# A change to a kernel

A Trainium2 kernel in raw Bass. Each change is traced through the code before it is run; then its result is given, and at the end why.

## The inputs

The reference program's inputs, by name, type and shape:

~~~text
L0_attn_x: float32 [2, 2048, 128]
L0_attn_wq: float32 [128, 128]
L0_attn_bq: float32 [128]
L0_attn_wk: float32 [128, 128]
L0_attn_bk: float32 [128]
L0_attn_wv: float32 [128, 128]
L0_attn_bv: float32 [128]
L0_ffn_router_w: float32 [128, 8]
L0_ffn_router_b: float32 [8]
L0_ffn_expert_w: float32 [8, 128, 128]
L0_ffn_expert_b: float32 [8, 128]
L1_attn_ln1_g: float32 [128]
L1_attn_ln1_b: float32 [128]
L1_attn_ln2_g: float32 [128]
L1_attn_ln2_b: float32 [128]
L1_attn_rms_in_w: float32 [128]
L1_attn_Wq: float32 [128, 128]
L1_attn_Wk: float32 [128, 128]
L1_attn_Wv: float32 [128, 256]
L1_attn_conv_q_w: float32 [128, 4]
L1_attn_conv_k_w: float32 [128, 4]
L1_attn_conv_v_w: float32 [256, 4]
L1_attn_Wa: float32 [128, 4]
L1_attn_dt_bias: float32 [4]
L1_attn_A_log: float32 [4]
L1_attn_Wb: float32 [128, 4]
L1_attn_Wg: float32 [128, 256]
L1_attn_o_norm_w: float32 [64]
L1_attn_Wo: float32 [256, 128]
L1_attn_W2: float32 [128, 128]
L1_attn_b2: float32 [128]
L1_ffn_gate_w: float32 [128, 8]
L1_ffn_gate_b: float32 [8]
L1_ffn_w1: float32 [8, 128, 512]
L1_ffn_b1: float32 [8, 512]
L1_ffn_w2: float32 [8, 512, 128]
L1_ffn_b2: float32 [8, 128]
~~~

## The kernel

This version passes the check below. Parts that the changes do not touch are left out, as marked.

~~~python
import concourse.bass as bass
from concourse import mybir
from contextlib import ExitStack
F32 = mybir.dt.float32
F32R = mybir.dt.float32r
ALU = mybir.AluOpType
ACT = mybir.ActivationFunctionType
AX = mybir.AxisListType
P = 128
B, S, D = 2, 2048, 128
TILES = B * S // P
GT = 4
GROUPS = TILES // GT
GW = GT * P
E = 8
F = 512
FC = F // P
LN_EPS = 1e-5
def wait_alone(eng, passed, sem, value):
    eng.wait_ge(sem, value)
    eng.sem_inc(passed, 1)
class Semaphores:
    def __init__(self, ctx, nc, name):
        self.nc, self.name, self.held, self.stack = nc, name, [], ExitStack()
        ctx.callback(self.clear)
# ... lines 26 to 40 left out
class Chain:
    def __init__(self, eng, sem, passed=None):
        self.eng, self.sem, self.base, self.n, self.outer = eng, sem, 0, 0, []
        self.passed = passed
    def turn(self, i, per):
        self.outer.append((self.base, self.n, per))
        self.base, self.n = self.base + self.n + i * per, 0
    def leave(self, count):
        base, n, per = self.outer.pop()
        assert self.n == per, ("links in a pass", self.n, per)
        self.base, self.n = base, n + count * per
# ... lines 52 to 55 left out
    def link(self, ins):
        self.eng.wait_ge(self.sem, self.mark(ins))
    def link_alone(self, ins):
        wait_alone(self.eng, self.passed, self.sem, self.mark(ins))
class Front:
    def __init__(self, ctx, sem, nc, name, X, ident, neg_half, banks, psum, passed):
        self.passed = passed
        self.nc, self.X, self.ident, self.neg_half = nc, X, ident, neg_half
        self.banks, self.psum = banks, psum
        sb = lambda n, s, dt=F32: ctx.enter_context(nc.sbuf_tensor(f"{name}_{n}", s, dt))
        self.stats = sb("stats", [P, GT, 6])
        self.mv = sb("mean_var", [P, GT, 2])
        self.veps = sb("var_eps", [P, GT])
        self.rstd = sb("rstd", [P, GT])
        self.xn = sb("xn", [P, GT, D])
        self.var_ready = sem("var_ready")
        self.veps_ready = sem("veps_ready")
        self.rstd_ready = sem("rstd_ready")
        self.xn_ready = sem("xn_ready")
        self.xt_ready = sem("xt_ready")
        self.high_ready = sem("high_ready")
        self.low_ready = sem("low_ready")
    def rows(self, g):
        return self.X[:, bass.ts(g, GT), :]
    def vector_stats(self, dve, chain, g):
        nc, x = self.nc, self.rows(g)
        for t in range(GT):
            ins = nc.vector.bn_stats(self.stats[:, t, :], x[:, t, :])
        chain.link_alone(ins)
        for t in range(GT):
            ins = nc.vector.bn_aggr(self.mv[:, t, :], self.stats[:, t, :])
        ins.then_inc(self.var_ready, 1)
    def gpsimd_rstd(self, pool, g):
        nc = self.nc
        wait_alone(pool, self.passed, self.var_ready, g + 1)
        nc.gpsimd.tensor_scalar(self.veps[:], self.mv[:, :, 1], LN_EPS, None, ALU.add)\
            .then_inc(self.veps_ready, 1)
        wait_alone(pool, self.passed, self.veps_ready, g + 1)
        nc.gpsimd.tensor_tensor(self.rstd[:], self.veps[:], self.neg_half[:], ALU.pow)\
            .then_inc(self.rstd_ready, 1)
    def vector_normalize(self, dve, g, first=False):
        nc, x = self.nc, self.rows(g)
        dve.wait_ge(self.rstd_ready, g + 1)
        if not first:
            dve.wait_ge(self.xt_ready, g)
        for t in range(GT):
            ins = nc.vector.tensor_scalar(self.xn[:, t, :], x[:, t, :], self.mv[:, t, 0:1],
                                          self.rstd[:, t:t + 1], ALU.subtract, ALU.mult)
        ins.then_inc(self.xn_ready, 1)
    def tensor_transpose(self, pe, g, par):
        pe.wait_ge(self.xn_ready, g + 1)
        for t in range(GT):
            ins = self.nc.tensor.transpose(self.psum[:, self.banks[par], t * P:(t + 1) * P],
                                           self.xn[:, t, :], self.ident[:])
        ins.then_inc(self.xt_ready, 1)
    def scalar_high(self, act, g, par, high):
        act.wait_ge(self.xt_ready, g + 1)
        self.nc.scalar.activation(high, self.psum[:, self.banks[par], :], ACT.Copy)\
            .then_inc(self.high_ready, 1)
    def vector_low(self, dve, g, par, high, low):
        dve.wait_ge(self.high_ready, g + 1)
        self.nc.vector.tensor_tensor(low, self.psum[:, self.banks[par], :], high.bitcast(F32),
                                     ALU.subtract).then_inc(self.low_ready, 1)
def three_products(pe_nc, out, left, right, start=True, stop=True, skip=False):
    (lh, ll), (rh, rl) = left, right
    for n, (a, b) in enumerate(((lh, rh), (lh, rl), (ll, rh))):
        ins = pe_nc.tensor.matmul(out, a, b, start=(start and n == 0), stop=(stop and n == 2),
                                  skip_group_check=skip)
    return ins
def first_mixture(nc, name, X, ident, neg_half, psum, W, first_wait):
    with ExitStack() as ctx:
        sb = lambda n, s, dt=F32: ctx.enter_context(nc.sbuf_tensor(f"{name}_{n}", s, dt))
        sem = Semaphores(ctx, nc, name)
        fr = Front(ctx, sem, nc, name, X, ident, neg_half, (0, 1), psum, W.passed)
        xh, xl = sb("xh", [P, 2, GW], F32R), sb("xl", [P, 2, GW], F32R)
        lg, ex, eq = sb("logits", [P, GT, E]), sb("exps", [P, GT, E]), sb("eq", [P, GT, E])
# ... lines 132 to 134 left out
        LOGITS, CT, OUT = 2, 3, (4, 6)
        dve_chain = sem("dve_chain")
        logits_ready, shifted_ready, exp_ready = sem("logits_ready"), sem("shifted_ready"), sem("exp_ready")
# ... lines 138 to 176 left out
        with nc.Block() as block:
# ... lines 178 to 229 left out
            def _(pe):
                def route(g, par):
                    pe.wait_ge(fr.low_ready, g + 1)
                    for t in range(GT):
                        tok = slice(t * P, (t + 1) * P)
# ... lines 235 to 237 left out
                def experts(g, par, t, first=False):
                    tok = slice(t * P, (t + 1) * P)
                    if not (first and t < 2):
                        pe.wait_ge(experts_used, g * GT + t - 1)
                    for half in range(2):
                        cols = slice(half * 4 * D, (half + 1) * 4 * D)
# ... lines 244 to 254 left out
                def bias(g):
# ... lines 256 to 280 left out
def attention(nc, name, X, ident, neg_half, psum, W):
    SCALE = float(D) ** -0.5
# ... lines 283 to 285 left out
    with ExitStack() as ctx:
        sb = lambda n, s, dt=F32: ctx.enter_context(nc.sbuf_tensor(f"{name}_{n}", s, dt))
        sem = Semaphores(ctx, nc, name)
        fr = Front(ctx, sem, nc, name, X, ident, neg_half, (0, 1), psum, W.passed)
        xh, xl = sb("xh", [P, GW], F32R), sb("xl", [P, GW], F32R)
# ... lines 291 to 301 left out
        dve_chain = sem("dve_chain")
# ... lines 303 to 308 left out
        with nc.Block() as block:
# ... lines 310 to 365 left out
            def _(pool):
                def stage(i, j, par):
                    cols = bass.ts(j, P)
                    nc.gpsimd.tensor_copy(qsh[:, par, :], qh[:, cols])
                    nc.gpsimd.tensor_copy(qsl[:, par, :], ql[:, cols]).then_inc(staged, 1)
                with pool.Fori(0, B) as b:
                    with pool.Fori(0, GB) as j:
# ... lines 373 to 376 left out
                        nc.gpsimd.tensor_tensor(vl[:, tiles, :], v32[:], vh[:, tiles, :].bitcast(F32),
                                                ALU.subtract).then_inc(vl_ready, 1)
# ... lines 379 to 387 left out
            def _(act):
                def project(g, cols, tiles):
# ... lines 390 to 396 left out
                    nc.scalar.activation(vh[:, tiles, :], v32[:], ACT.Copy).then_inc(vh_ready, 1)
                def exps(i, par, c):
                    act.wait_ge(nbias_ready, i + 1)
                    nc.scalar.activation(prob[:, c * 512:(c + 1) * 512], psum[:, c, :], ACT.Exp,
                                         bias=nbias[:, par:par + 1], scale=SCALE,
                                         accum_out=rsum[:, par, c:c + 1]).then_inc(exp_ready, 1)
                def high(i, c):
                    act.wait_ge(pt_ready, i * NC + c + 1)
                    nc.scalar.activation(ph[:, c % 2, :], psum[:, TB[c % 2], :], ACT.Copy)\
                        .then_inc(ph_ready, 1)
# ... lines 407 to 427 left out
            def _(pe):
                def project(g):
                    fr.tensor_transpose(pe, g, 0)
                    pe.wait_ge(fr.low_ready, g + 1)
                    three_products(nc, psum[:, KB, :], (W.wkh[:], W.wkl[:]), (xh[:], xl[:])).then_inc(k_ready, 1)
                    three_products(nc, psum[:, QB, :], (W.wqh[:], W.wql[:]), (xh[:], xl[:])).then_inc(q_ready, 1)
                    for t in range(GT):
                        tok = slice(t * P, (t + 1) * P)
                        ins = three_products(nc, psum[:, VB, tok], (xh[:, tok], xl[:, tok]), (W.wvh[:], W.wvl[:]))
# ... lines 437 to 440 left out
                def scores(i, par, first=False):
                    pe.wait_ge(staged, i + 1)
                    for c in range(NC):
                        if not first:
                            pe.wait_ge(exp_ready, (i - 1) * NC + c + 1)
                        cols = slice(c * 512, (c + 1) * 512)
                        three_products(nc, psum[:, c, :], (qsh[:, par, :], qsl[:, par, :]),
                                       (kh[:, cols], kl[:, cols])).then_inc(scores_ready, 1)
                def turn(i, c):
                    pe.wait_ge(exp_ready, i * NC + c + 1)
                    for k in range(4):
                        cols = slice((c * 4 + k) * P, (c * 4 + k + 1) * P)
                        ins = nc.tensor.transpose(psum[:, TB[c % 2], k * P:(k + 1) * P], prob[:, cols], ident[:])
                    ins.then_inc(pt_ready, 1)
                def weigh(i, par, c):
                    pe.wait_ge(pl_ready, i * NC + c + 1)
                    for k in range(4):
                        tok = slice(k * P, (k + 1) * P)
                        ins = three_products(nc, psum[:, OB[par], 0:D], (ph[:, c % 2, tok], pl[:, c % 2, tok]),
# ... lines 460 to 463 left out
                def outputs(i, par):
                    turn(i, 0)
                    turn(i, 1)
                    weigh(i, par, 0)
                    turn(i, 2)
                    weigh(i, par, 1)
                    turn(i, 3)
                    weigh(i, par, 2)
                    weigh(i, par, 3)
                with pe.Fori(0, B) as b:
                    with pe.Fori(0, GB) as j:
                        project(b * GB + j)
                    pe.wait_ge(vl_ready, b * GB + GB)
                    scores(b * QT, 0, first=True)
                    with pe.Fori(0, QT // 2 - 1) as j:
                        for par in range(2):
                            scores(b * QT + j * 2 + par + 1, 1 - par)
                            outputs(b * QT + j * 2 + par, par)
# ... lines 482 to 519 stand in the diff
                chain = Chain(dve, dve_chain, W.passed)
                def vector_first(mask):
# ... lines 522 to 537 stand in the diff
                chain.link(nc.vector.tensor_tensor(one[:], lg[:], bc(top[:]), ALU.is_equal))
                vector_first(one)
                chain.link(nc.vector.scalar_tensor_tensor(tmp[:], one[:], -3e38, lg[:], ALU.mult, ALU.add))
                chain.link(nc.vector.tensor_reduce(top[:], tmp[:], AX.X, ALU.max))
                chain.link(nc.vector.tensor_tensor(two[:], tmp[:], bc(top[:]), ALU.is_equal))
                vector_first(two)
                chain.link(nc.vector.tensor_tensor(one[:], one[:], two[:], ALU.add))
                dve.wait_ge(exp_ready, 1)
                chain.link(nc.vector.tensor_tensor(one[:], one[:], ex[:], ALU.mult))
                chain.link(nc.vector.tensor_reduce(tot[:], one[:], AX.X, ALU.add))
                chain.link(nc.vector.reciprocal(top[:], tot[:]))
                nc.vector.scalar_tensor_tensor(coef[:], one[:], 0.5, bc(top[:]), ALU.mult, ALU.mult)\
                    .then_inc(coef_ready, 1)
                for g in range(GROUPS):
                    dve.wait_ge(bias_ready, g + 1)
                    x = fr.rows(g)
                    nc.vector.tensor_tensor(x, psum[:, 4 + g % 4, :].rearrange("p (t d) -> p t d", d=D), x, ALU.add)\
# ... lines 555 to 660 stand in the diff
                                              coef[:, n * TILES // 2:(n + 1) * TILES // 2, :]
                                              .rearrange("p t e -> p (t e)"), ident[:])
                ins.then_inc(ct_ready, 1)
                pe.wait_ge(coefT_ready, 1)
                pe.wait_ge(b2_loaded, TILES // 2 * 16)
                for g in range(GROUPS):
                    if g >= 4:
                        pe.wait_ge(bias_used, g - 3)
                    n, q = g // 4, g % 4
# ... lines 670 to 709 stand in the diff
KEY, VAL = H * KD, H * VD
CONV = 4
RMS_EPS = 1e-6
NQ = TILES * H
def row_stats(nc, eng, chain, stats, mv, src):
    for t in range(GT):
        ins = nc.vector.bn_stats(stats[:, t, :], src[:, t, :])
    chain.link_alone(ins)
    for t in range(GT):
        ins = nc.vector.bn_aggr(mv[:, t, :], stats[:, t, :])
    return ins
def inverse_root(nc, pool, passed, sem, count, out, src, tmp, scale, eps, power):
    nc.gpsimd.tensor_scalar(tmp, src, scale, eps, ALU.mult, ALU.add).then_inc(sem, 1)
    wait_alone(pool, passed, sem, count + 1)
    nc.gpsimd.tensor_tensor(out, tmp, power, ALU.pow).then_inc(sem, 1)
def delta_inputs(nc, X, ident, neg_half, psum, W, M):
    with ExitStack() as ctx:
        sb = lambda n, s, dt=F32: ctx.enter_context(nc.sbuf_tensor(f"in_{n}", s, dt))
        sem = Semaphores(ctx, nc, "in")
        stats, mv = sb("stats", [P, GT, 6]), sb("mv", [P, GT, 2])
# ... lines 730 to 732 left out
        hT = sb("hT", [P, GW])
        cv = sb("cv", [P, 4, GW + CONV - 1])
        acc, th = sb("acc", [P, 4, GW]), sb("th", [P, 4, GW])
        sg = sb("sg", [P, GT, VAL])
        sq2, ss2, rq, rqt = sb("sq2", [P, 2, GW]), sb("ss2", [P, 32]), sb("rq", [P, 32]), sb("rqt", [P, 32])
        fac, nh32 = sb("fac", [P, 32]), sb("nh32", [P, 32])
        dve_chain, pool_chain, act_chain = sem("dve_chain"), sem("pool_chain"), sem("act_chain")
        mv_ready, r1_ready, r2_ready, y_ready, ss_ready, r3_ready, h_ready = (
            sem(n) for n in ("mv_ready", "r1_ready", "r2_ready", "y_ready", "ss_ready", "r3_ready", "h_ready"))
# ... lines 742 to 751 left out
        with nc.Block() as block:
            @block.vector
            def _(dve):
                chain = Chain(dve, dve_chain, W.passed)
                dve.wait_ge(wloaded, 16 * M.n_loads)
                with dve.Fori(0, B) as b:
                    chain.turn(b, 1 + (GROUPS // B) * 15)
                    chain.link_alone(nc.vector.memset(cv[:, :, GW:GW + CONV - 1], 0.0))
                    with dve.Fori(0, GROUPS // B) as j:
                        chain.turn(j, 15)
                        g = b * (GROUPS // B) + j
                        x, rows = X[:, bass.ts(g, GT), :], bass.ts(g, GT)
                        row_stats(nc, dve, chain, stats, mv, x).then_inc(mv_ready, 1)
# ... lines 765 to 771 left out
                        row_stats(nc, dve, chain, stats, mv, h0).then_inc(mv_ready, 1)
# ... lines 773 to 778 left out
                        nc.vector.tensor_tensor(y[:], y[:], tiles4(M.ln1b[:]), ALU.add).then_inc(y_ready, 1)
# ... lines 780 to 782 left out
                        ins.then_inc(h_ready, 1)
                        nc.vector.tensor_copy(cv[:, :, 0:CONV - 1], cv[:, :, GW:GW + CONV - 1]).then_inc(halo_ready, 1)
# ... lines 785 to 793 left out
                        for c in range(4):
                            dve.wait_ge(th_ready, g * 4 + c + 1)
                            nc.vector.scalar_tensor_tensor(th[:, c, :], th[:, c, :], 1.0, acc[:, c, :],
                                                           ALU.add, ALU.mult).then_inc(s2_ready, 1)
# ... lines 798 to 875 left out
            def _(pe):
                with pe.Fori(0, GROUPS) as g:
# ... lines 878 to 893 left out
                    for t in range(GT):
                        tok = slice(t * P, (t + 1) * P)
# ... lines 896 to 905 left out
def delta_decays(nc, psum, M):
    with ExitStack() as ctx:
        sb = lambda n, s, dt=F32: ctx.enter_context(nc.sbuf_tensor(f"dec_{n}", s, dt))
        sem = Semaphores(ctx, nc, "dec")
# ... lines 910 to 913 left out
        dve_chain, act_ready, na_ready, pe_ready, g_ready, tot_ready = (
            sem(n) for n in ("dve_chain", "act_ready", "na_ready", "pe_ready", "g_ready", "tot_ready"))
        flat = lambda t: t[:].rearrange("p t h -> p (t h)")
# ... lines 917 to 962 left out
def delta_scan(nc, ident, psum, M):
    with ExitStack() as ctx:
        sb = lambda n, s, dt=F32: ctx.enter_context(nc.sbuf_tensor(f"sc_{n}", s, dt))
        sem = Semaphores(ctx, nc, "sc")
# ... lines 967 to 973 left out
        T, TT, X = sb("T", [P, U, 32]), sb("TT", [P, U, 32]), sb("X", [P, U, 32])
# ... lines 975 to 980 left out
        dve_chain = sem("dve_chain")
# ... lines 982 to 989 left out
        XB, YB = 0, 1
# ... lines 991 to 1000 left out
        with nc.Block() as block:
# ... lines 1002 to 1119 left out
            def _(pe):
# ... lines 1121 to 1128 left out
                with pe.Fori(0, STEPS) as i:
# ... lines 1130 to 1141 left out
                    for bb in range(B):
                        for h in range(H):
                            rows = slice(32 * h, 32 * h + 32)
# ... lines 1145 to 1156 left out
                    for u in range(U):
                        for n in (0, 2):
                            top, low = slice(32 * n, 32 * n + 32), slice(32 * n + 32, 32 * n + 64)
# ... lines 1160 to 1165 left out
                    for u in range(U):
                        for n in (0, 2):
                            top, low = slice(32 * n, 32 * n + 32), slice(32 * n + 32, 32 * n + 64)
# ... lines 1169 to 1195 left out
                    for bb in range(B):
                        mm(psum[:, 6, bb * VAL:(bb + 1) * VAL], T4[:, bb, 3, :], Sd[:, bb, :], start=(bb == 0), stop=False,
                           skip_group_check=True)
# ... lines 1199 to 1203 left out
                    for bb in range(B):
                        for h in range(H):
                            cols = slice(bb * VAL + h * VD, bb * VAL + (h + 1) * VD)
# ... lines 1207 to 1211 left out
def delta_outputs(nc, X, ident, neg_half, psum, W, M):
    with ExitStack() as ctx:
        sb = lambda n, s, dt=F32: ctx.enter_context(nc.sbuf_tensor(f"out_{n}", s, dt))
        sem = Semaphores(ctx, nc, "out")
        sq, o1 = sb("sq", [P, GT, VAL]), sb("o1", [P, GT, VAL])
        ss, r, rt, nh, half = (sb(n, [P, GT * H]) for n in ("ss", "r", "rt", "nh", "half"))
        oT, hT = sb("oT", [P, 2, GW]), sb("hT", [P, GW])
        x1, y, z = sb("x1", [P, GT, D]), sb("y", [P, GT, D]), sb("z", [P, GT, D])
        stats, mv, r2 = sb("stats", [P, GT, 6]), sb("mv", [P, GT, 2]), sb("r2", [P, GT])
        dve_chain, consts = sem("dve_chain"), sem("consts")
# ... lines 1222 to 1229 left out
        with nc.Block() as block:
            @block.vector
            def _(dve):
# ... lines 1233 to 1235 left out
                with dve.Fori(0, GROUPS) as g:
                    ch.turn(g, LINKS)
                    rows = bass.ts(g, GT)
# ... lines 1239 to 1269 left out
            def _(pool):
                nc.gpsimd.memset(nh[:], -0.5).then_inc(consts, 1)
                nc.gpsimd.memset(half[:], 0.5).then_inc(consts, 1)
                pool.wait_ge(consts, 2)
                with pool.Fori(0, GROUPS) as g:
# ... lines 1275 to 1277 left out
                    nc.gpsimd.tensor_tensor(r[:], rt[:], half[:], ALU.mult).then_inc(r_ready, 1)
# ... lines 1279 to 1281 left out
            def _(act):
                with act.Fori(0, GROUPS) as g:
                    nc.scalar.activation(sq[:], M.v[:, bass.ts(g, GT), :], ACT.Square).then_inc(sq_ready, 1)
                    act.wait_ge(ot_ready, g + 1)
                    nc.scalar.activation(oT[:], psum[:, 0:2, :], ACT.Copy).then_inc(oT_ready, 1)
                    act.wait_ge(ht_ready, g + 1)
                    nc.scalar.activation(hT[:], psum[:, 3, :], ACT.Copy).then_inc(hT_ready, 1)
# ... lines 1289 to 1291 left out
            def _(pe):
                with pe.Fori(0, GROUPS) as g:
# ... lines 1294 to 1304 left out
                    pe.wait_ge(y_ready, g + 1)
# ... lines 1306 to 1313 left out
def gated_delta(nc, X, ident, neg_half, psum, W, A):
    with ExitStack() as ctx:
        sb = lambda n, s, dt=F32: ctx.enter_context(nc.sbuf_tensor(f"gd_{n}", s, dt))
        M = Holder()
        M.passed = W.passed
        M.mean, M.rstd = sb("mean", [P, TILES, 1]), sb("rstd", [P, TILES])
# ... lines 1320 to 1325 left out
        M.wab, M.wo, M.w2 = sb("wab", [P, 2 * H]), sb("wo", [P, 2, D]), sb("w2", [P, D])
# ... lines 1327 to 1330 left out
        M.upto, M.after, M.ones = (consts[:, n * P:(n + 1) * P] for n in range(3))
        M.bmask, M.hmask = consts[:, 384:640], consts[:, 640:644]
        M.eye32, M.level = consts[:, 644:676], consts[:, 676:836].rearrange("p (l k) -> p l k", k=32)
        a = lambda n: A[f"L1_attn_{n}"]
        row = lambda n: a(n).partition_broadcast(P)
        M.loads = [
            (M.wq[:], a("Wq")), (M.wk[:], a("Wk")), (M.wv[:], a("Wv")), (M.wg[:], a("Wg")),
            (M.wab[:, 0:H], a("Wa")), (M.wab[:, H:], a("Wb")), (M.wo[:], a("Wo").rearrange("(n p) d -> p n d", p=P)),
            (M.w2[:], a("W2")), (M.ln1g[:], row("ln1_g")), (M.ln1b[:], row("ln1_b")), (M.ln2g[:], row("ln2_g")),
            (M.ln2b[:], row("ln2_b")), (M.b2[:], row("b2")), (M.rmsw[:], a("rms_in_w").unsqueeze(1)),
            (M.convw[:, 0, :], a("conv_q_w")), (M.convw[:, 1, :], a("conv_k_w")),
            (M.convw[:, 2:4, :], a("conv_v_w").rearrange("(n p) i -> p n i", p=P)), (M.onw[:], row("o_norm_w")),
            (M.dtb[:], row("dt_bias")), (M.alog[:], row("A_log")), (consts[:], A["masks"]),
        ]
        M.n_loads = len(M.loads)
        delta_inputs(nc, X, ident, neg_half, psum, W, M)
        delta_decays(nc, psum, M)
        delta_scan(nc, ident, psum, M)
        delta_outputs(nc, X, ident, neg_half, psum, W, M)
# ... lines 1350 to 1353 left out
    upto, after, ones = r <= c, r > c, np.ones((P, P))
# ... lines 1355 to 1358 left out
    level = [(((r % 32) // n) % 2 == 1) & (c32 // n == (r % 32) // n - 1) for n in (1, 2, 4, 8, 16)]
    return np.concatenate([upto, after, ones, bmask, hmask, eye] + level, axis=1).astype(np.float32)
def build(nc, A, out, phases=(0,1,2,3,4,5)):
    ctx = ExitStack()
    with ctx:
        sb = lambda n, s, dt=F32: ctx.enter_context(nc.sbuf_tensor(n, s, dt))
        sem = lambda n: ctx.enter_context(nc.semaphore(n))
        X = sb("X", [P, TILES, D])
        ident = sb("ident", [P, P])
        neg_half = sb("neg_half", [P, GT])
        psum = ctx.enter_context(nc.psum_tensor("psum", [P, 8, 512], F32))
        W = Holder()
        W.passed = sem("passed")
        rw = sb("rw", [P, E])
        W.ewh, W.ewl = sb("ewh", [P, E * D], F32R), sb("ewl", [P, E * D], F32R)
        W.rwh, W.rwl = sb("rwh", [P, E], F32R), sb("rwl", [P, E], F32R)
# ... lines 1375 to 1380 stand in the diff
        W.wql, W.wkl, W.wvl = (sb(n, [P, D], F32R) for n in ("wql", "wkl", "wvl"))
        W.bq, W.bk, W.bvb = sb("bq", [P, 1]), sb("bk", [P, 1]), sb("bvb", [P, D])
        qkvT_ready, ident_ready = sem("qkvT_ready"), sem("ident_ready")
        x_loaded, w_loaded = sem("x_loaded"), sem("w_loaded")
        consts_ready, ident_zero, ranks = sem("consts_ready"), sem("ident_zero"), sem("ranks")
        w_high, w_low = sem("w_high"), sem("w_low")
        x_dram = A["L0_attn_x"].rearrange("b (t p) d -> p (b t) d", p=P)
        with nc.sbuf_tensor("ew", [P, E * D], F32) as ew, nc.Block() as block:
            @block.sync
            def _(sp):
                sp.dma_start(ew[:].rearrange("p (e d) -> p e d", d=D),
                             A["L0_ffn_expert_w"].rearrange("e h d -> h e d")).then_inc(w_loaded, 16)
                sp.dma_start(rw[:], A["L0_ffn_router_w"]).then_inc(w_loaded, 16)
                sp.dma_start(W.rb[:], A["L0_ffn_router_b"].partition_broadcast(P)).then_inc(w_loaded, 16)
                sp.dma_start(W.eb[:], A["L0_ffn_expert_b"]).then_inc(w_loaded, 16)
                for n, w in enumerate(("wq", "wk", "wv")):
                    sp.dma_start(wraw[:, n, :], A[f"L0_attn_{w}"]).then_inc(w_loaded, 16)
                sp.dma_start(W.bq[:], A["L0_attn_bq"].unsqueeze(1)).then_inc(w_loaded, 16)
                sp.dma_start(W.bk[:], A["L0_attn_bk"].unsqueeze(1)).then_inc(w_loaded, 16)
                sp.dma_start(W.bvb[:], A["L0_attn_bv"].partition_broadcast(P)).then_inc(w_loaded, 16)
                sp.dma_start(gw[:], A["L1_ffn_gate_w"]).then_inc(w_loaded, 16)
                sp.dma_start(W.gb[:], A["L1_ffn_gate_b"].partition_broadcast(P)).then_inc(w_loaded, 16)
                sp.dma_start(b1raw[:], A["L1_ffn_b1"].rearrange("e (c p) -> (e c) p", p=P)).then_inc(w_loaded, 16)
                sp.dma_start(X[:], x_dram).then_inc(x_loaded, 16)
            @block.gpsimd
            def _(pool):
                nc.gpsimd.memset(ident[:], 0.0).then_inc(ident_zero, 1)
                pool.wait_ge(ident_zero, 1)
                nc.gpsimd.affine_select(ident[:], ident[:], [[-1, P]], ALU.not_equal, 1.0, base=0,
                                        channel_multiplier=1).then_inc(consts_ready, 1)
                nc.gpsimd.memset(neg_half[:], -0.5).then_inc(consts_ready, 1)
                for e in range(E):
                    nc.gpsimd.memset(W.rank[:, e:e + 1], float(E - e)).then_inc(consts_ready, 1)
                pool.wait_ge(x_loaded, 16)
            @block.scalar
            def _(act):
                act.wait_ge(w_loaded, 208)
                nc.scalar.activation(W.ewh[:], ew[:], ACT.Copy).then_inc(w_high, 1)
                nc.scalar.activation(W.rwh[:], rw[:], ACT.Copy).then_inc(w_high, 1)
                nc.scalar.activation(W.gwh[:], gw[:], ACT.Copy).then_inc(w_high, 1)
                act.wait_ge(b1T_ready, 1)
                nc.scalar.activation(W.b1T[:], psum[:, 1, 0:E * FC], ACT.Copy)
                act.wait_ge(qkvT_ready, 1)
                for n, h in enumerate((W.wqh, W.wkh, W.wvh)):
                    nc.scalar.activation(h[:], psum[:, 0, n * D:(n + 1) * D], ACT.Copy).then_inc(w_high, 1)
            @block.tensor
            def _(pe):
                pe.wait_ge(w_loaded, 208)
                pe.wait_ge(consts_ready, 1)
                nc.tensor.transpose(psum[:, 1, 0:E * FC], b1raw[:], ident[0:E * FC, 0:E * FC]).then_inc(b1T_ready, 1)
# ... lines 1431 to 1434 left out
            def _(dve):
                dve.wait_ge(w_high, 2)
                nc.vector.tensor_tensor(W.ewl[:], ew[:], W.ewh[:].bitcast(F32), ALU.subtract).then_inc(w_low, 1)
                nc.vector.tensor_tensor(W.rwl[:], rw[:], W.rwh[:].bitcast(F32), ALU.subtract).then_inc(w_low, 1)
                dve.wait_ge(w_high, 3)
                nc.vector.tensor_tensor(W.gwl[:], gw[:], W.gwh[:].bitcast(F32), ALU.subtract).then_inc(w_low, 1)
                dve.wait_ge(w_high, 6)
                for n, (h, l) in enumerate(((W.wqh, W.wql), (W.wkh, W.wkl), (W.wvh, W.wvl))):
                    nc.vector.tensor_tensor(l[:], psum[:, 0, n * D:(n + 1) * D], h[:].bitcast(F32),
                                            ALU.subtract).then_inc(w_low, 1)
# ... lines 1445 to 1457 left out
        with nc.Block() as block:
            @block.sync
            def _(sp):
                sp.dma_start(out.rearrange("b (t p) d -> p (b t) d", p=P), X[:]).then_inc(stored, 16)
                sp.wait_ge(stored, 16)
# ... lines 1463 to 1484 left out
~~~

## The check

Each version is built for the chip and then run in the instruction-level simulator with its race detector on. The run must end, and the outputs must be finite and agree with the reference within bounds. A version can fail by a data race, a semaphore race, a deadlock, NaN or inf, wrong values, a read of memory that it has not written, or a refusal by the build. The simulator fills memory that was never written with NaN and refuses most reads of bytes that still belong to an earlier tile. The race detector takes semaphore waits and drains, with what follows from them, as order. Queue order serves between TensorE's matmuls and transposes, except in the row-tile case below; on another engine it does not order a compute instruction's write after an earlier compute instruction's read, whatever the distance. It also counts as data races, when nothing orders them, two engines on one PSUM bank and 32-partition quadrant, reads included; two matmuls from different row tiles of one tiling mode into one bank and quadrant; and two Pool instructions in which different Q7 cores both read or both write the same 16 partitions, the cores being counted from each operand's start partition. A wait on an engine's compute instruction covers its earlier compute instructions. Most reads of SBUF or PSUM bytes last written under another tensor's name are refused, padding included.

## Change 1, to the kernel above

~~~diff
--- before.py
+++ after.py
@@ -482,38 +482,83 @@
                     scores(b * QT + QT - 1, 1)
                     outputs(b * QT + QT - 2, 0)
                     outputs(b * QT + QT - 1, 1)
+class WholeFront:
+    def __init__(self, ctx, sem, nc, name, X, ident, psum, banks, passed):
+        self.nc, self.X, self.ident, self.psum, self.banks, self.passed = nc, X, ident, psum, banks, passed
+        sb = lambda n, s, dt=F32: ctx.enter_context(nc.sbuf_tensor(f"{name}_{n}", s, dt))
+        self.stats, self.mv = sb("stats", [P, TILES, 6]), sb("mean_var", [P, TILES, 2])
+        self.veps, self.rstd, self.power = sb("var_eps", [P, TILES]), sb("rstd", [P, TILES]), sb("power", [P, TILES])
+        self.xn = sb("xn", [P, 2, GT, D])
+        self.power_ready, self.var_ready, self.veps_ready, self.rstd_ready = (
+            sem("power_ready"), sem("var_ready"), sem("veps_ready"), sem("rstd_ready"))
+        self.xn_ready, self.xt_ready = sem("xn_ready"), sem("xt_ready")
+    def rows(self, g):
+        return self.X[:, bass.ts(g, GT), :]
+    def vector_stats(self, dve, chain):
+        nc = self.nc
+        for t in range(TILES):
+            ins = nc.vector.bn_stats(self.stats[:, t, :], self.X[:, t, :])
+        chain.link(ins)
+        for t in range(TILES):
+            ins = nc.vector.bn_aggr(self.mv[:, t, :], self.stats[:, t, :])
+        ins.then_inc(self.var_ready, 1)
+        dve.wait_ge(self.rstd_ready, 1)
+    def gpsimd_rstd(self, pool):
+        nc = self.nc
+        nc.gpsimd.memset(self.power[:], -0.5).then_inc(self.power_ready, 1)
+        pool.wait_ge(self.power_ready, 1)
+        pool.wait_ge(self.var_ready, 1)
+        nc.gpsimd.tensor_scalar(self.veps[:], self.mv[:, :, 1], LN_EPS, None, ALU.add).then_inc(self.veps_ready, 1)
+        pool.wait_ge(self.veps_ready, 1)
+        nc.gpsimd.tensor_tensor(self.rstd[:], self.veps[:], self.power[:], ALU.pow).then_inc(self.rstd_ready, 1)
+    def vector_normalize(self, dve, g, par, first=False):
+        if not first:
+            dve.wait_ge(self.xt_ready, g - 1)
+        for t in range(GT):
+            tile = bass.ds(g * GT + t, 1)
+            row = lambda ap: ap.rearrange("p o d -> p (o d)")
+            ins = self.nc.vector.tensor_scalar(self.xn[:, par, t, :], row(self.X[:, tile, :]),
+                                               row(self.mv[:, tile, 0:1]), self.rstd[:, tile],
+                                               ALU.subtract, ALU.mult)
+        ins.then_inc(self.xn_ready, 1)
+    def tensor_transpose(self, pe, g, par):
+        pe.wait_ge(self.xn_ready, g + 1)
+        for t in range(GT):
+            ins = self.nc.tensor.transpose(self.psum[:, self.banks[par], t * P:(t + 1) * P],
+                                           self.xn[:, par, t, :], self.ident[:])
+        ins.then_inc(self.xt_ready, 1)
 def second_mixture(nc, name, X, ident, neg_half, psum, W, A):
     with ExitStack() as ctx:
         sb = lambda n, s, dt=F32: ctx.enter_context(nc.sbuf_tensor(f"{name}_{n}", s, dt))
         sem = Semaphores(ctx, nc, name)
-        fr = Front(ctx, sem, nc, name, X, ident, neg_half, (0, 1), psum, W.passed)
-        xh, xl = sb("xh", [P, GW], F32R), sb("xl", [P, GW], F32R)
-        allh, alll = sb("allh", [P, GROUPS, GW], F32R), sb("alll", [P, GROUPS, GW], F32R)
+        HB, YB, CT, LOGITS = (0, 1, 2, 3), (4, 5), 6, 7
+        fr = WholeFront(ctx, sem, nc, name, X, ident, psum, (0, 1), W.passed)
+        xh, xl = sb("xh", [P, GROUPS, GW], F32R), sb("xl", [P, GROUPS, GW], F32R)
+        xT = sb("xT", [P, 2, GW])
         lg, ex = sb("logits", [P, TILES, E]), sb("exps", [P, TILES, E])
         one, two, tmp = sb("one", [P, TILES, E]), sb("two", [P, TILES, E]), sb("tmp", [P, TILES, E])
         top, tot, pick = sb("top", [P, TILES]), sb("total", [P, TILES]), sb("pick", [P, TILES])
         coef = sb("coef", [P, TILES, E])
         coefT = sb("coefT", [P, 2, P])
         b2diag = sb("b2diag", [P, TILES // 2 * D])
-        diag_zero, b2_loaded = sem("diag_zero"), sem("b2_loaded")
-        raw1, raw2 = sb("raw1", [P, 2, F]), sb("raw2", [P, 2, FC, D])
+        w1, w2 = sb("w1", [P, E, F]), sb("w2", [P, E, FC * D])
         w1h, w1l = sb("w1h", [P, 2, F], F32R), sb("w1l", [P, 2, F], F32R)
-        w2h, w2l = sb("w2h", [P, 2, FC, D], F32R), sb("w2l", [P, 2, FC, D], F32R)
-        hh, hl, hf = sb("hh", [P, FC, GW], F32R), sb("hl", [P, FC, GW], F32R), sb("hf", [P, FC, GW])
-        LOGITS, CT, YB = 2, 3, (4, 5)
-        dve_chain = sem("dve_chain")
-        logits_ready, logits_used, copied = sem("logits_ready"), sem("logits_used"), sem("copied")
+        h = sb("h", [P, 2, FC, GW])
+        dve_chain, diag_zero, b2_loaded = sem("dve_chain"), sem("diag_zero"), sem("b2_loaded")
+        w1_loaded, w2_loaded = sem("w1_loaded"), sem("w2_loaded")
+        high_ready, xT_ready, low_ready, logits_ready, logits_used = (
+            sem("high_ready"), sem("xT_ready"), sem("low_ready"), sem("logits_ready"), sem("logits_used"))
         shifted_ready, exp_ready, coef_ready = sem("shifted_ready"), sem("exp_ready"), sem("coef_ready")
         ct_ready, coefT_ready, bias_ready, bias_used = (
             sem("ct_ready"), sem("coefT_ready"), sem("bias_ready"), sem("bias_used"))
-        raw_loaded = [sem("raw_loaded0"), sem("raw_loaded1")]
-        w_high, w_low, expert_done = sem("w_high"), sem("w_low"), sem("expert_done")
-        h_ready, hh_ready, hf_ready, hl_ready = sem("h_ready"), sem("hh_ready"), sem("hf_ready"), sem("hl_ready")
-        y_ready, y_used = sem("y_ready"), sem("y_used")
+        w_high, w_low = sem("w_high"), sem("w_low")
+        up_ready, h_ready, y_ready, y_used = sem("up_ready"), sem("h_ready"), sem("y_ready"), sem("y_used")
         def bc(ap):
             return ap.unsqueeze(2).to_broadcast([P, TILES, E])
         def rank():
             return W.rank[:].unsqueeze(1).to_broadcast([P, TILES, E])
+        def flat(t, g):
+            return t[:, bass.ds(g, 1), :].rearrange("p o d -> p (o d)")
         with nc.Block() as block:
             @block.vector
             def _(dve):
@@ -522,16 +567,28 @@
                     chain.link(nc.vector.tensor_tensor(mask[:], mask[:], rank(), ALU.mult))
                     chain.link(nc.vector.tensor_reduce(pick[:], mask[:], AX.X, ALU.max))
                     chain.link(nc.vector.tensor_tensor(mask[:], mask[:], bc(pick[:]), ALU.is_equal))
-                with dve.Fori(0, GROUPS) as g:
-                    chain.turn(g, 1)
-                    fr.vector_stats(dve, chain, g)
-                    fr.vector_normalize(dve, g, first=True)
-                    fr.vector_low(dve, g, 0, xh[:], xl[:])
+                def parts(g, par):
+                    dve.wait_ge(high_ready, g + 1)
+                    nc.vector.tensor_tensor(flat(xl, g), psum[:, fr.banks[par], :], flat(xh, g).bitcast(F32),
+                                            ALU.subtract).then_inc(low_ready, 1)
+                def add_logits(g, par):
                     dve.wait_ge(logits_ready, g + 1)
                     nc.vector.tensor_tensor(
-                        lg[:, bass.ts(g, GT), :], psum[:, LOGITS, 0:GT * E].rearrange("p (t e) -> p t e", e=E),
+                        lg[:, bass.ts(g, GT), :],
+                        psum[:, LOGITS - par, 0:GT * E].rearrange("p (t e) -> p t e", e=E),
                         W.gb[:].unsqueeze(1).to_broadcast([P, GT, E]), ALU.add).then_inc(logits_used, 1)
-                chain.leave(GROUPS)
+                fr.vector_stats(dve, chain)
+                fr.vector_normalize(dve, 0, 0, first=True)
+                fr.vector_normalize(dve, 1, 1, first=True)
+                parts(0, 0)
+                with dve.Fori(0, GROUPS // 2 - 1) as j:
+                    for par in range(2):
+                        fr.vector_normalize(dve, j * 2 + par + 2, par)
+                        parts(j * 2 + par + 1, 1 - par)
+                        add_logits(j * 2 + par, par)
+                parts(GROUPS - 1, 1)
+                add_logits(GROUPS - 2, 0)
+                add_logits(GROUPS - 1, 1)
                 dve.wait_ge(logits_used, GROUPS)
                 chain.link(nc.vector.tensor_reduce(top[:], lg[:], AX.X, ALU.max))
                 nc.vector.tensor_tensor(ex[:], lg[:], bc(top[:]), ALU.subtract).then_inc(shifted_ready, 1)
@@ -555,106 +612,124 @@
                         .then_inc(bias_used, 1)
                 dve.wait_ge(bias_used, GROUPS)
                 dve.sem_inc(y_used, 2)
-                def hidden(e, g):
-                    for c in range(FC):
-                        dve.wait_ge(h_ready, (e * GROUPS + g) * FC + c + 1)
-                        dve.wait_ge(hh_ready, (e * GROUPS + g) * FC + c + 1)
-                        nc.vector.tensor_scalar(hf[:, c, :], psum[:, c, :], W.b1T[:, bass.ds(e * FC + c, 1)], 0.0,
-                                                ALU.add, ALU.max).then_inc(hf_ready, 1)
                 def combine(e, g, par):
                     dve.wait_ge(y_ready, e * GROUPS + g + 1)
                     for t in range(GT):
-                        x = X[:, bass.ds(g * GT + t, 1), :].rearrange("p o d -> p (o d)")
+                        x = flat(X, g * GT + t)
                         c = coef[:, bass.ds(g * GT + t, 1), bass.ds(e, 1)].rearrange("p o d -> p (o d)")
                         ins = nc.vector.scalar_tensor_tensor(x, psum[:, YB[par], t * D:(t + 1) * D], c, x,
                                                              ALU.mult, ALU.add)
                     ins.then_inc(y_used, 1)
                 with dve.Fori(0, E) as e:
                     dve.wait_ge(y_used, e * GROUPS + 2)
-                    hidden(e, 0)
-                    with dve.Fori(0, GROUPS // 2 - 1) as j:
-                        for par in range(2):
-                            hidden(e, j * 2 + par + 1)
-                            combine(e, j * 2 + par, par)
-                    hidden(e, GROUPS - 1)
-                    combine(e, GROUPS - 2, 0)
-                    combine(e, GROUPS - 1, 1)
+                    with dve.Fori(0, GROUPS // 2) as j:
+                        combine(e, j * 2, 0)
+                        combine(e, j * 2 + 1, 1)
                 dve.wait_ge(y_used, E * GROUPS + 2)
             @block.gpsimd
             def _(pool):
+                def low(e, par):
+                    wait_alone(pool, W.passed, w_high, e + 1)
+                    nc.gpsimd.tensor_tensor(w1l[:, par, :], flat(w1, e), w1h[:, par, :].bitcast(F32),
+                                            ALU.subtract).then_inc(w_low, 1)
+                fr.gpsimd_rstd(pool)
                 nc.gpsimd.memset(b2diag[:], 0.0).then_inc(diag_zero, 1)
-                with pool.Fori(0, GROUPS) as g:
-                    fr.gpsimd_rstd(pool, g)
-                    wait_alone(pool, W.passed, fr.low_ready, g + 1)
-                    nc.gpsimd.tensor_copy(allh[:, bass.ds(g, 1), :].rearrange("p o d -> p (o d)"), xh[:])
-                    nc.gpsimd.tensor_copy(alll[:, bass.ds(g, 1), :].rearrange("p o d -> p (o d)"), xl[:])\
-                        .then_inc(copied, 1)
                 with pool.Fori(0, E // 2) as j:
-                    for par in range(2):
-                        e = j * 2 + par
-                        wait_alone(pool, W.passed, w_high, e * 2 + 2)
-                        nc.gpsimd.tensor_tensor(w1l[:, par, :], raw1[:, par, :], w1h[:, par, :].bitcast(F32),
-                                                ALU.subtract).then_inc(w_low, 1)
-                        nc.gpsimd.tensor_tensor(w2l[:, par], raw2[:, par], w2h[:, par].bitcast(F32),
-                                                ALU.subtract).then_inc(w_low, 1)
-                        with pool.Fori(0, GROUPS) as g:
-                            for c in range(FC):
-                                n = (e * GROUPS + g) * FC + c + 1
-                                wait_alone(pool, W.passed, hf_ready, n)
-                                nc.gpsimd.tensor_tensor(hl[:, c, :], hf[:, c, :], hh[:, c, :].bitcast(F32),
-                                                        ALU.subtract).then_inc(hl_ready, 1)
+                    low(j * 2, 0)
+                    low(j * 2 + 1, 1)
             @block.sync
             def _(sp):
+                for half in range(2):
+                    es = slice(half * E // 2, (half + 1) * E // 2)
+                    sp.dma_start(w1[:, es, :], A["L1_ffn_w1"][es].rearrange("e p f -> p e f")).then_inc(w1_loaded, 16)
+                for half in range(2):
+                    es = slice(half * E // 2, (half + 1) * E // 2)
+                    for e in range(es.start, es.stop):
+                        sp.dma_start(w2[:, e, :].rearrange("p (c d) -> p c d", d=D),
+                                     A["L1_ffn_w2"][e].rearrange("(c p) d -> p c d", p=P)).then_inc(w2_loaded, 16)
                 sp.wait_ge(diag_zero, 1)
                 for t in range(TILES // 2):
                     sp.dma_start(b2diag[t * E:(t + 1) * E, t * D:(t + 1) * D], A["L1_ffn_b2"])\
                         .then_inc(b2_loaded, 16)
-                def load(e, par):
-                    w1, w2 = A["L1_ffn_w1"], A["L1_ffn_w2"]
-                    sp.dma_start(raw1[:, par, :], w1[bass.ds(e, 1), :, :].rearrange("o p f -> p (o f)"))\
-                        .then_inc(raw_loaded[par], 16)
-                    sp.dma_start(raw2[:, par], w2[bass.ds(e, 1), :, :].rearrange("o (c p) d -> p (o c) d", p=P))\
-                        .then_inc(raw_loaded[par], 16)
-                load(0, 0)
-                load(1, 1)
-                with sp.Fori(1, E // 2) as j:
-                    for par in range(2):
-                        sp.wait_ge(w_low, (j * 2 + par - 2) * 2 + 2)
-                        load(j * 2 + par, par)
             @block.scalar
             def _(act):
-                with act.Fori(0, GROUPS) as g:
-                    fr.scalar_high(act, g, 0, xh[:])
+                def parts(g, par):
+                    act.wait_ge(fr.xt_ready, g + 1)
+                    nc.scalar.activation(flat(xh, g), psum[:, fr.banks[par], :], ACT.Copy).then_inc(high_ready, 1)
+                    nc.scalar.activation(xT[:, par, :], psum[:, fr.banks[par], :], ACT.Copy).then_inc(xT_ready, 1)
+                def high(e, par):
+                    nc.scalar.activation(w1h[:, par, :], flat(w1, e), ACT.Copy).then_inc(w_high, 1)
+                def hidden(e, g, par):
+                    for c in range(FC):
+                        act.wait_ge(up_ready, (e * GROUPS + g) * FC + c + 1)
+                        nc.scalar.activation(h[:, par, c, :], psum[:, HB[c], :], ACT.Relu,
+                                             bias=W.b1T[:, bass.ds(e * FC + c, 1)]).then_inc(h_ready, 1)
+                with act.Fori(0, GROUPS // 2) as j:
+                    parts(j * 2, 0)
+                    parts(j * 2 + 1, 1)
+                act.wait_ge(w1_loaded, 32)
+                high(0, 0)
                 act.wait_ge(shifted_ready, 1)
                 nc.scalar.activation(ex[:], ex[:], ACT.Exp).then_inc(exp_ready, 1)
+                high(1, 1)
                 act.wait_ge(ct_ready, 1)
                 nc.scalar.activation(coefT[:].rearrange("p a b -> p (a b)"), psum[:, CT, 0:2 * P], ACT.Copy)\
                     .then_inc(coefT_ready, 1)
-                def parts(e, j, par):
-                    act.wait_ge(raw_loaded[par], j * 32 + 32)
-                    nc.scalar.activation(w1h[:, par, :], raw1[:, par, :], ACT.Copy).then_inc(w_high, 1)
-                    nc.scalar.activation(w2h[:, par], raw2[:, par], ACT.Copy).then_inc(w_high, 1)
-                with act.Fori(0, E // 2) as j:
-                    for par in range(2):
-                        e = j * 2 + par
-                        parts(e, j, par)
-                        with act.Fori(0, GROUPS) as g:
-                            for c in range(FC):
-                                act.wait_ge(h_ready, (e * GROUPS + g) * FC + c + 1)
-                                nc.scalar.activation(hh[:, c, :], psum[:, c, :], ACT.Relu,
-                                                     bias=W.b1T[:, bass.ds(e * FC + c, 1)]).then_inc(hh_ready, 1)
+                def expert(e, par_e, ahead=True):
+                    with act.Fori(0, GROUPS // 2) as i:
+                        hidden(e, i * 2, 0)
+                        hidden(e, i * 2 + 1, 1)
+                    if ahead:
+                        high(e + 2, par_e)
+                with act.Fori(0, E // 2 - 1) as j:
+                    expert(j * 2, 0)
+                    expert(j * 2 + 1, 1)
+                expert(E - 2, 0, ahead=False)
+                expert(E - 1, 1, ahead=False)
             @block.tensor
             def _(pe):
-                with pe.Fori(0, GROUPS) as g:
-                    fr.tensor_transpose(pe, g, 0)
-                    pe.wait_ge(fr.low_ready, g + 1)
+                def logits(g, par, first=False):
+                    pe.wait_ge(xT_ready, g + 1)
+                    if not first:
+                        pe.wait_ge(logits_used, g - 1)
                     for t in range(GT):
                         tok = slice(t * P, (t + 1) * P)
-                        ins = three_products(nc, psum[:, LOGITS, t * E:(t + 1) * E],
-                                             (xh[:, tok], xl[:, tok]), (W.gwh[:], W.gwl[:]))
+                        ins = nc.tensor.matmul(psum[:, LOGITS - par, t * E:(t + 1) * E], xT[:, par, tok], W.gw[:],
+                                               start=True, stop=True)
                     ins.then_inc(logits_ready, 1)
-                    pe.wait_ge(copied, g + 1)
-                    pe.wait_ge(logits_used, g + 1)
+                fr.tensor_transpose(pe, 0, 0)
+                fr.tensor_transpose(pe, 1, 1)
+                for par in range(2):
+                    logits(par, par, first=True)
+                    pe.wait_ge(low_ready, par + 1)
+                    fr.tensor_transpose(pe, par + 2, par)
+                with pe.Fori(1, GROUPS // 2 - 1) as j:
+                    for par in range(2):
+                        logits(j * 2 + par, par)
+                        pe.wait_ge(low_ready, j * 2 + par + 1)
+                        fr.tensor_transpose(pe, j * 2 + par + 2, par)
+                logits(GROUPS - 2, 0)
+                logits(GROUPS - 1, 1)
+                pe.wait_ge(low_ready, GROUPS)
+                pe.wait_ge(logits_used, GROUPS)
+                def up(e, g, c, par_e):
+                    x = [flat(a, g) for a in (xh, xl)]
+                    cols = slice(c * P, (c + 1) * P)
+                    three_products(nc, psum[:, HB[c], :], (w1h[:, par_e, cols], w1l[:, par_e, cols]), x)\
+                        .then_inc(up_ready, 1)
+                def down(e, g, c, par):
+                    if c == 0:
+                        pe.wait_ge(y_used, e * GROUPS + g + 1)
+                    for t in range(GT):
+                        tok = slice(t * P, (t + 1) * P)
+                        ins = nc.tensor.matmul(psum[:, YB[par], tok], h[:, par, c, tok],
+                                               w2[:, bass.ds(e, 1), c * D:(c + 1) * D].rearrange("p o d -> p (o d)"),
+                                               start=(c == 0 and t == 0), stop=(c == FC - 1), skip_group_check=True)
+                    if c == FC - 1:
+                        ins.then_inc(y_ready, 1)
+                pe.wait_ge(w_low, 1)
+                for c in range(FC):
+                    up(0, 0, c, 0)
                 pe.wait_ge(coef_ready, 1)
                 for n in range(2):
                     ins = nc.tensor.transpose(psum[:, CT, n * P:(n + 1) * P],
@@ -670,40 +745,26 @@
                     nc.tensor.matmul(psum[:, 4 + g % 4, :], coefT[:, n, :], b2diag[:, q * GW:(q + 1) * GW],
                                      start=True, stop=True).then_inc(bias_ready, 1)
                 pe.wait_ge(bias_used, GROUPS)
-                def up(e, g, c, par_e):
-                    x = [a[:, bass.ds(g, 1), :].rearrange("p o d -> p (o d)") for a in (allh, alll)]
-                    cols = slice(c * P, (c + 1) * P)
-                    three_products(nc, psum[:, c, :], (w1h[:, par_e, cols], w1l[:, par_e, cols]), x)\
-                        .then_inc(h_ready, 1)
-                def down(e, g, c, par_e, par):
-                    pe.wait_ge(hl_ready, (e * GROUPS + g) * FC + c + 1)
-                    if c == 0:
-                        pe.wait_ge(y_used, e * GROUPS + g + 1)
-                    for t in range(GT):
-                        tok = slice(t * P, (t + 1) * P)
-                        ins = three_products(nc, psum[:, YB[par], tok], (hh[:, c, tok], hl[:, c, tok]),
-                                             (w2h[:, par_e, c, :], w2l[:, par_e, c, :]),
-                                             start=(c == 0 and t == 0), stop=(c == FC - 1), skip=True)
-                    if c == FC - 1:
-                        ins.then_inc(y_ready, 1)
-                def group(e, g, par_e, par, last=False):
+                pe.wait_ge(w2_loaded, E * 16)
+                def group(e, g, par, ahead):
                     for c in range(FC):
-                        if c < 2:
-                            up(e, g, c + 2, par_e)
-                        elif not last:
-                            up(e, g + 1, c - 2, par_e)
-                        down(e, g, c, par_e, par)
-                with pe.Fori(0, E // 2) as j:
-                    for par_e in range(2):
-                        e = j * 2 + par_e
-                        pe.wait_ge(w_low, e * 2 + 2)
-                        up(e, 0, 0, par_e)
-                        up(e, 0, 1, par_e)
-                        with pe.Fori(0, GROUPS // 2 - 1) as i:
-                            group(e, i * 2, par_e, 0)
-                            group(e, i * 2 + 1, par_e, 1)
-                        group(e, GROUPS - 2, par_e, 0)
-                        group(e, GROUPS - 1, par_e, 1, last=True)
+                        pe.wait_ge(h_ready, (e * GROUPS + g) * FC + c + 1)
+                        if ahead:
+                            up(*ahead[0:2], c, ahead[2])
+                        down(e, g, c, par)
+                def expert(e, par_e, last=False):
+                    with pe.Fori(0, GROUPS // 2 - 1) as i:
+                        group(e, i * 2, 0, (e, i * 2 + 1, par_e))
+                        group(e, i * 2 + 1, 1, (e, i * 2 + 2, par_e))
+                    group(e, GROUPS - 2, 0, (e, GROUPS - 1, par_e))
+                    if not last:
+                        pe.wait_ge(w_low, e + 2)
+                    group(e, GROUPS - 1, 1, None if last else (e + 1, 0, 1 - par_e))
+                with pe.Fori(0, E // 2 - 1) as j:
+                    expert(j * 2, 0)
+                    expert(j * 2 + 1, 1)
+                expert(E - 2, 0)
+                expert(E - 1, 1, last=True)
 class Holder:
     pass
 H, KD, VD = 4, 32, 64
@@ -1375,6 +1436,7 @@
         W.rb, W.rank, W.eb = sb("rb", [P, E]), sb("rank", [P, E]), sb("eb", [E, D])
         wraw = sb("wraw", [P, 3, D])
         gw, b1raw = sb("gw", [P, E]), sb("b1raw", [E * FC, P])
+        W.gw = gw
         W.gwh, W.gwl, W.gb, W.b1T = sb("gwh", [P, E], F32R), sb("gwl", [P, E], F32R), sb("gb", [P, E]), sb("b1T", [P, E * FC])
         b1T_ready = sem("b1T_ready")
         W.wqh, W.wkh, W.wvh = (sb(n, [P, D], F32R) for n in ("wqh", "wkh", "wvh"))
~~~

### Trace

1. Hunks in order.
- New `WholeFront`: statistics for all 32 tiles at once; `xn` has two slots; transposes go to banks 0 and 1; semaphores `power_ready`, `var_ready`, `veps_ready`, `rstd_ready`, `xn_ready`, `xt_ready`.
- Allocations: `HB=(0,1,2,3)`, `YB=(4,5)`, `CT=6`, `LOGITS=7`; `xh`, `xl` hold all groups; new `xT`, `w1`, `w2`, `h`; new semaphores.
- DVE front: `parts`, `add_logits` (bank `7-par`), pipelined loop.
- Large hunk: DVE `hidden` removed; Pool `low`; SP loads all weights; ACT `parts`, `high`, `hidden`; PE `logits`, `up`, `down`, early `up(0,0,c,0)`.
- PE `group`/`expert` rewritten; wait on `w2_loaded`.
- `build`: `W.gw = gw`.

2. SBUF. Per partition: `xh`+`xl` 32 KiB, `w1`+`w2` 32, `h` 16, `w1h`+`w1l` 8, `b2diag` 8, `xT` 4, `xn` 4, six 1 KiB tiles, `coefT` 1, small ones about 2. With `X` (16) and the weights (about 15) the total is near 145 KiB, well under 208.

3. Pool `gpsimd_rstd`. `memset(power)` is followed by `wait_ge(power_ready, 1)`; `veps` is read after `wait_ge(veps_ready, 1)`; `mv` after `var_ready`. On DVE, `bn_aggr` follows `chain.link(ins)`, and normalize follows `wait_ge(rstd_ready, 1)`, which comes after `var_ready` through Pool. All closed by those waits.

4. `xn` slots. `vector_normalize(g)` for g≥2 waits `xt_ready >= g-1`, which means transposes 0..g-2 are done; g-2 last read slot `par`. g=2 waits 1, g=7 (j=2, par=1) waits 6. The loop j=0..2 gives normalize 2..7, `parts` 1..6, `add_logits` 0..5; the calls before the loop and the tail supply the rest. Each count reaches 8.

5. Banks 0 and 1, writes. Transpose g+2 into `banks[par]` follows `logits(g)` (`xT_ready >= g+1`, both ACT reads done) and `wait_ge(low_ready, g+1)` (DVE read done). Closed for overwrites.

6. Banks 0 and 1, readers. ACT `parts(g)` issues two reads of `psum[:, fr.banks[par], :]`: first `activation(flat(xh, g), ...).then_inc(high_ready, 1)`, then `activation(xT[:, par, :], ...).then_inc(xT_ready, 1)`. DVE `parts(g)` does `dve.wait_ge(high_ready, g + 1)` and then reads the same bank, all 128 partitions. Is the second ACT read ordered against the DVE read? For g=0: DVE's earlier waits are the chain, `rstd_ready` and `high_ready >= 1`. `high_ready` is raised by the first ACT instruction and covers only it and earlier ones. DVE never waits on `xT_ready`; its indirect route, `logits_ready`, first comes in `add_logits(0)`, after `parts(0)` and `parts(1)`. In the other direction, ACT's `xT` copy waits only on `xt_ready >= 1`, raised before any DVE read of the bank. So ScalarE and VectorE both read bank 0 with no order. The Trainium skill, "PSUM — Partial Sum Buffer", states that two engines on one bank and quadrant collide, a read against a read included, and the check counts this as a data race. The old `Front` had one ACT read per group, fully covered by `high_ready`. The pair recurs: g=1 on bank 1 (`wait_ge(high_ready, 2)`; the preceding `xt_ready >= 1` says nothing of ACT's second copy), and so on to g=7. In time, the two likely come close together: the DVE read becomes ready when the first copy completes, and the second copy is next in ACT's queue.

7. `xT` slots. ACT writes `xT[:, par]` for g+2 after `xt_ready >= g+3`; transpose g+2 follows `logits(g)` in the PE queue, and the wait covers earlier PE instructions. Safe.

8. Logits banks 7 and 6. `logits(g)` waits `logits_used >= g-1`, so `add_logits(g-2)` on the same bank is done. g=2 waits 1; g=7 waits 6. DVE reads after `logits_ready >= g+1`. Deadlock test: DVE `normalize(2)` needs transpose 0; `parts(1)` needs transpose 1; `add_logits(0)` needs `logits(0)`, which needs only `xT_ready >= 1`. PE's `low_ready >= 1` comes from `parts(0)`, and transpose 2 needs `xn_ready >= 3`, raised next. No cycle. `W.gw` is `gw`, loaded in `build` under `w_loaded`; both matmul operands are F32.

9. Early `up(0,0,c,0)` into banks 0..3. It follows `low_ready >= 8`, `xT_ready >= 8` (in `logits(7)`) and `w_low >= 1`. `w_low >= 1` needs `high(0,0)`, after `wait_ge(w1_loaded, 32)`, the full count of two DMAs. The `CT` transpose into bank 6 follows `logits_used >= 8`. Bias matmuls use banks 4..7; bank 6 is reused after `coefT_ready`, bank 7 after `logits_used`. ACT's `hidden(0,0)` reads banks 0..3, disjoint from these.

10. `w1h`/`w1l` slots. `high(e+2, par_e)` follows `hidden(e, 7)`, whose last wait is `up_ready >= (e*8+7)*4+4`: all `up` reads of slot `par_e` for expert e are complete. Pool's read of `w1h` in `low(e)` precedes `up(e,0)` via `w_low >= e+1`, so it is covered too. `low(e+2)` waits `w_high >= e+3`, raised by that same `high`, so the `w1l` overwrite is ordered. `w_high` counts: 2 + 6 = 8; Pool needs 8. PE waits `w_low >= e+2` before `up(e+1,0)`; for e=1 this needs `high(2,0)`, issued after `expert(0)` on ACT. Reachable.

11. `h` and banks `HB`. `up` ahead into `HB[c]` follows `h_ready >= n*4+c+1`, ACT's read of that bank. ACT writes `h[:, par, c]` for group n+2 after `up_ready` of (n+2, c), which PE issues in group n+1, after all `down` of group n. Closed by PE order.

12. `down` and `YB`. `y_used` starts at 2; group n waits `n+1`, meaning combine n-2 is finished. `start` only at c=0, t=0 clears the bank's bits, so t=1..3 overwrite, and later c accumulate. `w2_loaded >= 128` matches 8 DMAs. `X` across experts is ordered by `dve.wait_ge(y_used, e*GROUPS+2)`. `b2diag`: DMAs follow `diag_zero`.

13. Numerics. The down projection and logits now use plain fp32 matmuls; the Trainium skill does not say their accuracy, and any effect appears only at the end. Line 521 region `Chain` use: `mark` is left out; links without `turn` occur in the printed tail as well.

14. Weighing. Counts balance and no cycle appears. The one fault is step 6: the `xT` copy on ACT and the `xl` subtract on DVE read the same PSUM bank unordered, on every schedule, from group 0 of `second_mixture`. It is met before any output comparison. Forecast: a data race by PSUM bank conflict.

Verdict before the run: it fails with a data race (chance of passing: 4 in 100).

### Result

The version failed with a data race.

~~~text
PsumBankConflict: PSUM bank conflict (core 0): DVE READ(psum) and the earlier Activation READ(psum) both use PSUM bank 0, partitions 0-31, and nothing orders them: the earlier instruction is Activation instruction #345 and engine DVE is only synchronized with Activation instructions through #344.
Prior Instruction I-4141 : ACT Activation out=[dt.float32@ffn3_xT_set:[[1024, 128], [1, 512]]] in=[dt.float32@psum_set:[[4096, 128], [1, 512]], 0, 1, 0] func=ActivationFunctionType.Copy  update:S[ffn3_xT_ready]++1
Current Instruction I-3615 : DVE TensorTensor wait:S[ffn3_high_ready]>=1 out=[dt.float32r@ffn3_xl_set:[[4096, 128], [1, 512]]] in=[dt.float32@psum_set:[[4096, 128], [1, 512]], dt.float32@ffn3_xh_set:[[4096, 128], [1, 512]]] op=AluOpType.subtract  update:S[ffn3_low_ready]++1
~~~

## Trying a fix

Step 6 found this: Activation #345 is the `xT` copy, while `high_ready>=1` carries DVE only through #344. A repair can make the awaited count cover both bank reads. Swapping the two ACT copies does so for every group and leaves each semaphore its waiter.

~~~diff
--- before.py
+++ after.py
@@ -656,6 +656,6 @@
                 def parts(g, par):
                     act.wait_ge(fr.xt_ready, g + 1)
+                    nc.scalar.activation(xT[:, par, :], psum[:, fr.banks[par], :], ACT.Copy).then_inc(xT_ready, 1)
                     nc.scalar.activation(flat(xh, g), psum[:, fr.banks[par], :], ACT.Copy).then_inc(high_ready, 1)
-                    nc.scalar.activation(xT[:, par, :], psum[:, fr.banks[par], :], ACT.Copy).then_inc(xT_ready, 1)
                 def high(e, par):
                     nc.scalar.activation(w1h[:, par, :], flat(w1, e), ACT.Copy).then_inc(w_high, 1)
~~~

`high_ready` now rises with the second ACT read, so it covers the `xT` copy too. `xT_ready` no longer covers the `xh` copy, but each transpose into the bank, and the early `up`, also waits on `low_ready`, which follows `high_ready`. Counts and space are unchanged and no cycle appears. The remaining risk is a later fault in the rewritten expert pipeline that this race hid, or one resting on left-out lines. Chance of passing: 84 in 100.

The patched version passed the check.

The run confirms that the swap closes the race and that nothing behind it fails the check; the patched version was not run on a chip. It cures the fault, giving up only the `xl` subtract running beside the second ACT copy. "each transpose into the bank ... also waits on `low_ready`" is false for transposes 0 and 1, which come before any read of their own banks in `second_mixture`. With the two copies left in the failing order, waiting on `xT_ready` in DVE `parts` would likewise cover both reads.

## Why change 1 failed

The deciding rule is the one step 6 takes from the Trainium skill, "PSUM — Partial Sum Buffer": reads by two engines on one bank and quadrant collide. Before the change, `scalar_high` made the only ACT read of the bank in each group of the front and raised `high_ready` with it. The page makes ScalarE's queue strict FIFO, so the last read's count covers both. A chip could be harmed too (not run): the page reports status 1004 and mostly wrong data for colliding readers.

The trace in hindsight. Step 6 decided it, naming the pair, bank and group that the message reports. What a link waits for rests on `mark`, which is left out, as step 13 says. The trace named no second fault. The patched version differs from the failing one only by the swap, so under the check it settles step 13's doubts about plain fp32 matmul accuracy and the chain without `turn`, and shows that the space estimated in step 2 suffices.

To carry over. When an access to a PSUM bank is added on one engine, check that every access to the same bank and quadrant by another engine is ordered before or after it, reads against reads included. A wait on an earlier instruction of the engine does not cover the added access; a wait on the added access, or on a later compute instruction of that engine, does.
